# A change to a kernel

A Trainium2 kernel in Tile. Each change is traced through the code before it is run; then its result is given, and at the end why.

## The kernel

This version passes the check below.

~~~python
from contextlib import ExitStack
import concourse.bass as bass
import concourse.tile as tile
from concourse import mybir
from concourse.bass import ts
from concourse.masks import make_identity
from concourse._compat import with_exitstack
F32 = mybir.dt.float32
AF = mybir.ActivationFunctionType
ALU = mybir.AluOpType
AX = mybir.AxisListType
PSUM = bass.MemoryType.PSUM
DRAM = bass.MemoryType.DRAM
P = 128
T = 512
NB = T // P
EPS = 1e-5
NORM_MIN = 1e-12
TOP_K = 6
BIG = 1610612736.0
I32 = mybir.dt.int32
PAD = -1.2345678e33
GONE = -3.0e38
def alive(gen):
    try:
        next(gen)
    except StopIteration:
        return False
    return True
def rounds(k):
    for _ in range(k):
        yield
def beside(gens, gap):
    gens, going, wait = list(gens), [], 0
    while gens or going:
        going = [g for g in going if alive(g)]
        if gens and wait <= 0:
            g = gens.pop(0)
            wait = gap
            if alive(g):
                going.append(g)
        wait -= 1
        if gens or going:
            yield
@with_exitstack
def kernel_body(
    ctx: ExitStack,
    tc: tile.TileContext,
    x: bass.AP,
    w_in_t: bass.AP,
    w_conv: bass.AP,
    b_conv: bass.AP,
    w_dt_t: bass.AP,
    b_dt: bass.AP,
    w_bc_t: bass.AP,
    a_log: bass.AP,
    w_out_t: bass.AP,
    router_t: bass.AP,
    score_bias: bass.AP,
    gate_up_t: bass.AP,
    down_t: bass.AP,
    sh_gate_t: bass.AP,
    sh_up_t: bass.AP,
    sh_down_t: bass.AP,
    out: bass.AP,
):
    nc = tc.nc
    L, D = x.shape
    KD = D // P
    DI = w_dt_t.shape[0]
    M = DI // P
    G = M // 2
    NS = a_log.shape[1]
    TAPS = w_conv.shape[1]
    H = TAPS - 1
    SIZES = [T // 2] + [T] * (L // T - 1) + [T // 2]
    NC = len(SIZES)
    AT = [sum(SIZES[:c]) for c in range(NC)]
    E = router_t.shape[1]
    IS = sh_gate_t.shape[1]
    NSH = IS // P
    ID = D
    WT = D + 1
    RW = WT + E
    LANES = 2
    AHEAD = 2
    BANKS = 3
    SLOTS = (L - SIZES[-1]) * TOP_K // P + E - 1
    SLOTS += SLOTS % 2
    DUMMY = float(SLOTS * P)
    QC = -(-SLOTS // P)
    full = [max(0, (AT[c + 1] * TOP_K // P - (E - 1)) // 2 * 2) for c in range(NC - 1)]
    full[NC - 2] = SLOTS
    def blocks(c):
        return SIZES[c] // P
    const = ctx.enter_context(tc.tile_pool(name="const", bufs=1))
    stat = ctx.enter_context(tc.tile_pool(name="stat", bufs=1))
    q1 = ctx.enter_context(tc.tile_pool(name="q1", bufs=1))
    q2 = ctx.enter_context(tc.tile_pool(name="q2", bufs=2))
    dram = ctx.enter_context(tc.tile_pool(name="dram", bufs=2, space=DRAM))
    dr1 = ctx.enter_context(tc.tile_pool(name="dr1", bufs=1, space=DRAM))
    ps_m = ctx.enter_context(tc.tile_pool(name="ps_m", bufs=BANKS, space=PSUM))
    ctx.enter_context(tc.manual_schedule())
    held = [0]
    def room():
        while held[0] >= BANKS:
            yield
    def bank(name):
        held[0] += 1
        return ps_m.tile([P, T], F32, tag="mm", name=name)
    def free():
        held[0] -= 1
    threads = []
    def step():
        threads[:] = [g for g in threads if alive(g)]
    def drain(*gens):
        while any(g in threads for g in gens):
            step()
    ident = const.tile([P, P], F32, tag="ident", name="ident")
    make_identity(nc, ident)
    def normalize(rows, name):
        n = len(rows)
        mv = stat.tile([P, 16, 2], F32, tag="mv", name=f"mv_{name}")[:, :n]
        for b, row in enumerate(rows):
            st = stat.tile([P, 6], F32, tag="bn", name=f"bn_{name}_{b}", bufs=2)
            nc.vector.bn_stats(st, row)
            nc.vector.bn_aggr(mv[:, b, :], st)
        rstd = stat.tile([P, 16], F32, tag="rstd", name=f"rstd_{name}")[:, :n]
        nc.vector.tensor_scalar_add(rstd, mv[:, :, 1], EPS)
        yield
        nc.scalar.activation(rstd, rstd, AF.Sqrt)
        yield
        nc.vector.reciprocal(rstd, rstd)
        shift = stat.tile([P, 16], F32, tag="shift", name=f"shift_{name}")[:, :n]
        nc.vector.scalar_tensor_tensor(
            shift, mv[:, :, 0], -1.0, rstd, ALU.mult, ALU.mult
        )
        yield
        for b, row in enumerate(rows):
            nc.scalar.activation(
                row, row, AF.Identity, bias=shift[:, b : b + 1], scale=rstd[:, b : b + 1]
            )
    def load_expert_constants():
        nc.sync.dma_start(rw, router_t.rearrange("(k p) e -> p k e", p=P))
        nc.sync.dma_start(sbias, score_bias.partition_broadcast(P))
        nc.sync.dma_start(sg_w, sh_gate_t.rearrange("(k p) i -> p k i", p=P))
        nc.sync.dma_start(su_w, sh_up_t.rearrange("(k p) i -> p k i", p=P))
        nc.sync.dma_start(sd_w, sh_down_t.rearrange("(k p) d -> p k d", p=P))
        nc.vector.tensor_scalar_mul(sd_w, sd_w, 0.5)
    rw = const.tile([P, KD, E], F32, tag="rw", name="rw")
    sbias = const.tile([P, E], F32, tag="sbias", name="sbias")
    sg_w = const.tile([P, KD, IS], F32, tag="sg_w", name="sg_w")
    su_w = const.tile([P, KD, IS], F32, tag="su_w", name="su_w")
    sd_w = const.tile([P, NSH, D], F32, tag="sd_w", name="sd_w")
    ones = const.tile([P, P], F32, tag="ones", name="ones")
    nc.vector.memset(ones, 1.0)
    upto = const.tile([P, P], F32, tag="upto", name="upto")
    nc.gpsimd.affine_select(
        upto, ones, pattern=[[1, P]], compare_op=ALU.is_ge, fill=0.0,
        base=0, channel_multiplier=-1,
    )
    rows_i = const.tile([P, L // P + 1], I32, tag="rows_i", name="rows_i")
    nc.gpsimd.iota(rows_i, pattern=[[P, L // P + 1]], base=0, channel_multiplier=1)
    place_i = const.tile([P, QC], I32, tag="place_i", name="place_i")
    nc.gpsimd.iota(place_i, pattern=[[P * P, QC]], base=0, channel_multiplier=P)
    place = const.tile([P, QC], F32, tag="place", name="place")
    nc.vector.tensor_copy(place, place_i)
    expert_i = const.tile([P, E], I32, tag="expert_i", name="expert_i")
    nc.gpsimd.iota(expert_i, pattern=[[1, E]], base=0, channel_multiplier=0)
    expert_no = const.tile([P, E], F32, tag="expert_no", name="expert_no")
    nc.vector.tensor_copy(expert_no, expert_i)
    rows_f = const.tile([P, L // P + 1], F32, tag="rows_f", name="rows_f")
    nc.vector.tensor_copy(rows_f, rows_i)
    blank = const.tile([P, RW], F32, tag="blank", name="blank")
    nc.vector.memset(blank, 0.0)
    nc.vector.tensor_copy(blank[:, ID : ID + 1], rows_f[:, L // P : L // P + 1])
    run = const.tile([P, E], F32, tag="run", name="run")
    given = const.tile([P, E], F32, tag="given", name="given")
    done = const.tile([P, E], F32, tag="done", name="done")
    opened = const.tile([P, E], F32, tag="opened", name="opened")
    total = const.tile([P, 2], F32, tag="total", name="total")
    lst = const.tile([P, 2, QC], F32, tag="lst", name="lst")
    for t in (run, given, done, opened, total, lst):
        nc.vector.memset(t, 0.0)
    xs = dr1.tile([(SLOTS + 1) * P, RW], F32, tag="xs", name="xs")
    acc = [dr1.tile([L + P, D], F32, tag=f"acc{i}", name=f"acc_{i}") for i in range(LANES)]
    def blanked():
        cuts = list(range(0, SLOTS, 16)) + [SLOTS + 1]
        for lo, hi in zip(cuts[:-1], cuts[1:]):
            nc.scalar.dma_start(
                xs[lo * P : hi * P, :].rearrange("(j p) f -> p j f", p=P),
                blank.unsqueeze(1).to_broadcast([P, hi - lo, RW]),
            )
            yield
        for i in range(LANES):
            lo = 0 if i else L // P
            nc.scalar.dma_start(
                acc[i][lo * P :, :].rearrange("(j p) f -> p j f", p=P),
                blank[:, :D].unsqueeze(1).to_broadcast([P, L // P + 1 - lo, D]),
            )
            yield
    row_of, x1T_of, hms_of, puts_of = {}, {}, {}, {}
    z_done, copied = set(), set()
    puts, reads, adds = [], [], []
    def prepare(c):
        nb, Tc = blocks(c), SIZES[c]
        row = row_of[c]
        x1T = q1.tile([P, KD, T], F32, tag="x1T", name=f"x1T_{c}")
        prob = stat.tile([P, NB, E], F32, tag="prob", name=f"prob_{c}")[:, :nb]
        mask = stat.tile([P, NB, E], F32, tag="mask", name=f"mask_{c}")[:, :nb]
        hms = []
        x1T_of[c], hms_of[c] = x1T, hms
        def turned(k):
            yield from room()
            pt = bank(f"pt_{c}_{k}")
            for b in range(nb):
                nc.tensor.transpose(pt[:, ts(b, P)], row[:, b, ts(k, P)], ident)
            yield
            nc.scalar.copy(x1T[:, k, :Tc], pt[:, :Tc])
            free()
        yield from beside([turned(k) for k in range(KD)], 1)
        nc.scalar.copy(
            row[:, :nb, ID : ID + 1],
            rows_f[:, AT[c] // P : AT[c] // P + nb].unsqueeze(2),
        )
        yield
        yield from room()
        pr = bank(f"pr_{c}")
        lg = pr[:, : nb * E].rearrange("p (b e) -> p b e", e=E)
        for b in range(nb):
            for k in range(KD):
                nc.tensor.matmul(
                    lg[:, b, :], x1T[:, k, ts(b, P)], rw[:, k, :],
                    start=(k == 0), stop=(k == KD - 1),
                )
        yield
        mx = stat.tile([P, NB], F32, tag="mx", name=f"mx_{c}")[:, :nb]
        nc.vector.tensor_reduce(mx, lg, AX.X, ALU.max)
        nc.vector.tensor_sub(prob, lg, mx.unsqueeze(2).to_broadcast([P, nb, E]))
        free()
        yield
        nc.scalar.activation(prob, prob, AF.Exp)
        yield
        sm = stat.tile([P, NB], F32, tag="sm", name=f"sm_{c}")[:, :nb]
        nc.vector.tensor_reduce(sm, prob, AX.X, ALU.add)
        nc.vector.reciprocal(sm, sm)
        nc.vector.tensor_mul(prob, prob, sm.unsqueeze(2).to_broadcast([P, nb, E]))
        score = stat.tile([P, NB, E + 2], F32, tag="score", name=f"score_{c}")[:, :nb]
        left = stat.tile([P, NB, E + 2], F32, tag="left", name=f"left_{c}")[:, :nb]
        top = stat.tile([P, NB, 8], F32, tag="top", name=f"top_{c}")[:, :nb]
        nc.vector.memset(score[:, :, E:], PAD)
        nc.vector.tensor_add(
            score[:, :, :E], prob, sbias.unsqueeze(1).to_broadcast([P, nb, E])
        )
        for b in range(nb):
            nc.vector.max(top[:, b, :], score[:, b, :E])
        nc.vector.memset(top[:, :, TOP_K:], PAD)
        yield
        for b in range(nb):
            nc.vector.match_replace(left[:, b, :], top[:, b, :], score[:, b, :], GONE)
        nc.vector.tensor_tensor(mask, left[:, :, :E], score[:, :, :E], ALU.not_equal)
        nc.vector.tensor_mul(prob, mask, prob)
        sm = stat.tile([P, NB], F32, tag="psm", name=f"psm_{c}")[:, :nb]
        nc.vector.tensor_reduce(sm, prob, AX.X, ALU.add)
        nc.vector.tensor_scalar(sm, sm, NORM_MIN, 2.0, ALU.max, ALU.mult)
        nc.vector.reciprocal(sm, sm)
        nc.vector.tensor_mul(
            row[:, :nb, WT:RW], prob, sm.unsqueeze(2).to_broadcast([P, nb, E])
        )
        if c < NC - 1:
            yield from ranked(c, mask)
        def shared(i):
            yield from room()
            pg = bank(f"spg_{c}_{i}")
            for k in range(KD):
                nc.tensor.matmul(
                    pg[:, :Tc], sg_w[:, k, ts(i, P)], x1T[:, k, :Tc],
                    start=(k == 0), stop=(k == KD - 1),
                )
            yield
            gt = q1.tile([P, T], F32, tag="sg", name=f"sg_{c}_{i}")[:, :Tc]
            nc.scalar.activation(gt, pg[:, :Tc], AF.Tanh, scale=0.5)
            yield
            hm = q2.tile([P, T], F32, tag="shm", name=f"shm_{c}_{i}")[:, :Tc]
            nc.vector.scalar_tensor_tensor(hm, gt, 1.0, pg[:, :Tc], ALU.add, ALU.mult)
            free()
            yield from room()
            pu = bank(f"spu_{c}_{i}")
            for k in range(KD):
                nc.tensor.matmul(
                    pu[:, :Tc], su_w[:, k, ts(i, P)], x1T[:, k, :Tc],
                    start=(k == 0), stop=(k == KD - 1),
                )
            yield
            yield
            nc.vector.tensor_mul(hm, hm, pu[:, :Tc])
            free()
            hms.append(hm)
        for i in range(NSH):
            yield from shared(i)
        if c == NC - 1:
            return
        for h in range(nb // 2):
            yield
            yield from room()
            po = bank(f"spo_{c}_{h}").rearrange("p (b d) -> p b d", d=D)
            for b in range(2):
                for i in range(NSH):
                    nc.tensor.matmul(
                        po[:, b, :], hms[i][:, ts(2 * h + b, P)], sd_w[:, i, :],
                        start=(i == 0), stop=(i == NSH - 1),
                    )
            yield
            yield
            base = q1.tile([P, 2, D], F32, tag="base", name=f"base_{c}_{h}")
            nc.vector.tensor_add(base, po, row[:, 2 * h : 2 * h + 2, :D])
            free()
            yield
            lo = AT[c] + 2 * h * P
            i = nc.sync.dma_start(
                acc[0][lo : lo + 2 * P, :].rearrange("(b p) d -> p b d", p=P), base
            )
            for j in adds:
                tc.declare_no_dep(i.ins, j, reason="rows of earlier chunks")
    def ranked(c, mask):
        nb = blocks(c)
        at = stat.tile([P, NB, 8], I32, tag="at", name=f"at_{c}")[:, :nb]
        def sm_tile(what, shape=None):
            return stat.tile(shape or [P, E], F32, tag=what, name=f"{what}_{c}")
        before = sm_tile("before", [P, NB, E])[:, :nb]
        nc.vector.tensor_copy(before[:, 0, :], run)
        for b in range(1, nb):
            nc.vector.tensor_add(before[:, b, :], before[:, b - 1, :], mask[:, b - 1, :])
        nc.vector.tensor_add(run, before[:, nb - 1, :], mask[:, nb - 1, :])
        yield
        yield from room()
        pk = bank(f"pk_{c}")
        flat = pk[:, : nb * E]
        pc = pk[:, NB * E : NB * E + E]
        nc.tensor.matmul(
            flat, upto, mask.rearrange("p b e -> p (b e)"), start=True, stop=False
        )
        nc.tensor.matmul(
            flat, ones, before.rearrange("p b e -> p (b e)"), start=False, stop=True
        )
        nc.tensor.matmul(pc, ones, run, start=True, stop=True)
        yield
        yield
        up, down = sm_tile("up"), sm_tile("down")
        half = (P - 1) / 2.0
        nc.vector.tensor_scalar(up, pc, half, BIG, ALU.add, ALU.add)
        nc.vector.tensor_scalar_add(up, up, -BIG)
        if c < NC - 2:
            nc.vector.tensor_scalar(down, pc, -half, BIG, ALU.add, ALU.add)
            nc.vector.tensor_scalar_add(down, down, -BIG)
        else:
            nc.vector.tensor_copy(down, up)
        new, end, start = sm_tile("new"), sm_tile("end"), sm_tile("start")
        nc.vector.tensor_sub(new, up, given)
        nc.vector.tensor_tensor_scan(
            end, ones[:, :E], new, total[:, 0:1], ALU.mult, ALU.add
        )
        nc.vector.tensor_sub(start, end, new)
        off, delta = sm_tile("off"), sm_tile("delta")
        nc.vector.tensor_sub(off, start, given)
        nc.vector.scalar_tensor_tensor(
            delta, opened, float(P), start, ALU.add, ALU.subtract
        )
        key = sm_tile("key", [P, NB, E])[:, :nb]
        pk3 = flat.rearrange("p (b e) -> p b e", e=E)
        def wide(t):
            return t.unsqueeze(1).to_broadcast([P, nb, E])
        nc.vector.tensor_tensor(key, pk3, wide(given), ALU.is_le)
        nc.vector.tensor_mul(key, key, wide(delta))
        nc.vector.tensor_add(key, key, wide(off))
        nc.vector.tensor_add(key, key, pk3)
        nc.vector.tensor_mul(key, key, mask)
        free()
        best = sm_tile("best", [P, NB, 8])[:, :nb]
        for b in range(nb):
            nc.vector.max(best[:, b, :], key[:, b, :])
        nc.vector.tensor_scalar_add(at, best, -1.0)
        threads.append(copies(c, at))
        yield
        part, fin = sm_tile("part"), sm_tile("fin")
        nc.vector.tensor_sub(part, given, done)
        nc.vector.tensor_sub(fin, down, done)
        fend, fstart = sm_tile("fend"), sm_tile("fstart")
        nc.vector.tensor_tensor_scan(
            fend, ones[:, :E], fin, total[:, 1:2], ALU.mult, ALU.add
        )
        nc.vector.tensor_sub(fstart, fend, fin)
        base, first = sm_tile("base_e"), sm_tile("first")
        nc.vector.tensor_sub(base, start, part)
        nc.vector.scalar_tensor_tensor(
            base, base, -DUMMY, fstart, ALU.add, ALU.subtract
        )
        nc.vector.scalar_tensor_tensor(first, part, 0.0, delta, ALU.is_gt, ALU.mult)
        hot, one, val = (sm_tile(w, [P, QC, E]) for w in ("hot", "one", "val"))
        for q in range(QC):
            at_q = place[:, q : q + 1]
            nc.vector.tensor_scalar(one[:, q, :], fend, at_q, None, ALU.is_le)
            nc.vector.scalar_tensor_tensor(
                hot[:, q, :], fstart, at_q, one[:, q, :], ALU.is_le, ALU.subtract
            )
            nc.vector.scalar_tensor_tensor(
                one[:, q, :], fstart, at_q, hot[:, q, :], ALU.is_equal, ALU.mult
            )
            nc.vector.scalar_tensor_tensor(
                val[:, q, :], base, at_q, hot[:, q, :], ALU.add, ALU.mult
            )
        def wide_q(t):
            return t.unsqueeze(1).to_broadcast([P, QC, E])
        nc.vector.tensor_mul(one, one, wide_q(first))
        nc.vector.tensor_add(val, val, one)
        nc.vector.tensor_mul(hot, hot, wide_q(expert_no))
        got = sm_tile("got", [P, 2, QC])
        nc.vector.tensor_reduce(got[:, 0, :], val, AX.X, ALU.add)
        nc.vector.tensor_reduce(got[:, 1, :], hot, AX.X, ALU.add)
        nc.vector.tensor_add(lst, lst, got)
        li = stat.tile([P, 2, QC], I32, tag="li", name=f"li_{c}")
        nc.vector.tensor_scalar_add(li[:, 0, :], lst[:, 0, :], DUMMY)
        nc.vector.tensor_copy(li[:, 1, :], lst[:, 1, :])
        moved = sm_tile("moved")
        nc.vector.scalar_tensor_tensor(
            moved, end, -float(P), opened, ALU.add, ALU.subtract
        )
        nc.vector.scalar_tensor_tensor(moved, new, 0.0, moved, ALU.is_gt, ALU.mult)
        nc.vector.tensor_add(opened, opened, moved)
        nc.vector.tensor_copy(given, up)
        nc.vector.tensor_copy(done, down)
        nc.vector.tensor_copy(total[:, 0:1], end[:, E - 1 : E])
        nc.vector.tensor_copy(total[:, 1:2], fend[:, E - 1 : E])
        yield
        order = dram.tile([2, QC * P], I32, tag="order", name=f"order_{c}")
        with nc.allow_non_contiguous_dma(reason="two short lists"):
            nc.sync.dma_start(order.rearrange("v (q p) -> p v q", p=P), li)
        order_of[c] = order
    def copies(c, at):
        row, n = row_of[c], 0
        for b in range(blocks(c)):
            for k in range(TOP_K):
                yield
                n += 1
                if n % 3 == 0:
                    yield
                i = nc.gpsimd.indirect_dma_start(
                    out=xs,
                    out_offset=bass.IndirectOffsetOnAxis(ap=at[:, b, k : k + 1], axis=0),
                    in_=row[:, b, :],
                    in_offset=None,
                )
                for j in puts:
                    tc.declare_no_dep(i.ins, j, reason="rows of their own")
                for j in reads:
                    tc.declare_no_dep(i.ins, j, reason="rows of full tiles")
                puts.append(i.ins)
                puts_of.setdefault(c, []).append(i.ins.name)
        copied.add(c)
    order_of, values = {}, {}
    def behind_puts(ins, c):
        reads.append(ins)
        for j in puts:
            if j.name not in puts_of[c]:
                tc.declare_no_dep(ins, j, reason="rows of full tiles")
        for name in puts_of[c]:
            tc.add_manual_dep(
                ins, name,
                mybir.DependencyInfo(mybir.DependencyClass.Sync, mybir.DependencyReason.DATA),
                reason="rows of this chunk",
            )
    def loaded(c, j):
        both = c == NC - 2
        weights_by = nc.scalar if both else nc.sync
        if (j - (full[c - 1] if c else 0)) % 4 == 0:
            n = min(4, full[c] - j)
            v = [
                nc.values_load_multi_w_load_instructions(
                    order_of[c][w : w + 1, j : j + n],
                    engines=[mybir.EngineType.SP]
                    + ([mybir.EngineType.Activation] if both and w else []),
                    min_val=0, max_val=most,
                    skip_runtime_bounds_check_because="the lists hold rows and experts",
                )[1]
                for w, most in enumerate((SLOTS * P, E - 1))
            ]
            for i in range(n):
                values[j + i] = v[0][i], v[1][i]
        xt = q2.tile([P, 2, D + 1], F32, tag="xt", name=f"xt_{j}", bufs=3)
        wt = q2.tile([P, 2], F32, tag="wt", name=f"wt_{j}", bufs=5)
        gu, dn = [], []
        for i in range(2):
            r, e = values[j + i]
            a = nc.sync.dma_start(xt[:, i, :], xs[bass.ds(r, P), : D + 1])
            with nc.allow_non_contiguous_dma(reason="one weight a row"):
                b = nc.sync.dma_start(
                    wt[:, i : i + 1], xs[bass.ds(r, P), bass.ds(e + WT, 1)]
                )
            behind_puts(a.ins, c)
            behind_puts(b.ins, c)
            t = q2.tile([P, KD, 2 * P], F32, tag="gu", name=f"gu_{j + i}", bufs=6)
            weights_by.dma_start(
                t, gate_up_t[bass.ds(e, 1), :, :].rearrange("o (k p) i -> p (o k) i", p=P)
            )
            gu.append(t)
            t = q2.tile([P, D], F32, tag="dn", name=f"dn_{j + i}", bufs=8)
            weights_by.dma_start(t, down_t[bass.ds(e, 1), :, :].rearrange("o p d -> p (o d)"))
            dn.append(t)
        return xt, wt, gu, dn
    def pair(j, xt, wt, gu, dn):
        yield from room()
        pt = bank(f"pt_{j}")
        pt4 = pt.rearrange("p (i k t) -> p i k t", i=2, k=KD)
        for i in range(2):
            for k in range(KD):
                nc.tensor.transpose(pt4[:, i, k, :], xt[:, i, ts(k, P)], ident)
        yield
        xT = q2.tile([P, 2, KD, P], F32, tag="xsT", name=f"xsT_{j}")
        nc.scalar.copy(xT.rearrange("p i k t -> p (i k t)"), pt)
        free()
        no = q2.tile([P, 2], I32, tag="no", name=f"no_{j}", bufs=5)
        nc.scalar.copy(no, xt[:, :, D])
        yield
        yield from room()
        pg = bank(f"pg_{j}").rearrange("p (h i t) -> p h i t", h=2, i=2)
        for h in range(2):
            for i in range(2):
                for k in range(KD):
                    nc.tensor.matmul(
                        pg[:, h, i, :], gu[i][:, k, ts(h, P)], xT[:, i, k, :],
                        start=(k == 0), stop=(k == KD - 1),
                    )
        yield
        gt = q2.tile([P, 2, P], F32, tag="gt", name=f"gt_{j}")
        nc.scalar.activation(gt, pg[:, 0, :, :], AF.Tanh, scale=0.5)
        yield
        hm = q2.tile([P, 2, P], F32, tag="hm", name=f"hm_{j}")
        nc.vector.scalar_tensor_tensor(gt, gt, 1.0, pg[:, 0, :, :], ALU.add, ALU.mult)
        nc.vector.tensor_mul(hm, gt, pg[:, 1, :, :])
        free()
        yield
        yield from room()
        po = bank(f"po_{j}").rearrange("p (i d) -> p i d", i=2)
        for i in range(2):
            nc.tensor.matmul(po[:, i, :], hm[:, i, :], dn[i], start=True, stop=True)
        yield
        yt = q2.tile([P, 2, D], F32, tag="yt", name=f"yt_{j}")
        for i in range(2):
            nc.scalar.mul(yt[:, i, :], po[:, i, :], wt[:, i : i + 1])
        free()
        yield
        for i in range(2):
            yield
            a = nc.gpsimd.indirect_dma_start(
                out=acc[i % LANES],
                out_offset=bass.IndirectOffsetOnAxis(ap=no[:, i : i + 1], axis=0),
                in_=yt[:, i, :],
                in_offset=None,
                compute_op=ALU.add,
            )
            adds.append(a.ins)
    def tiles(c, gap):
        while c not in copied:
            yield
        js = list(range(full[c - 1] if c else 0, full[c], 2))
        st, going = {}, []
        for i in range(len(js) + AHEAD if js else 0):
            if i < len(js):
                st[i] = loaded(c, js[i])
            k = i - AHEAD
            if 0 <= k < len(js):
                g = pair(js[k], *st.pop(k))
                going.append(g)
                threads.append(g)
            yield from rounds(gap)
        while any(g in threads for g in going):
            yield
    with ExitStack() as c1:
        wp = c1.enter_context(tc.tile_pool(name="w1", bufs=1))
        p1 = c1.enter_context(tc.tile_pool(name="p1", bufs=1))
        p2 = c1.enter_context(tc.tile_pool(name="p2", bufs=2))
        p3 = c1.enter_context(tc.tile_pool(name="p3", bufs=3))
        ps_y = c1.enter_context(tc.tile_pool(name="ps_y", bufs=1, space=PSUM))
        ps_a = c1.enter_context(tc.tile_pool(name="ps_a", bufs=3, space=PSUM))
        x_in = {}
        def load_x(c):
            t = p1.tile([P, NB, D], F32, tag="x", name=f"x_{c}")[:, : blocks(c)]
            nc.sync.dma_start(
                t, x[AT[c] : AT[c] + SIZES[c], :].rearrange("(b p) d -> p b d", p=P)
            )
            x_in[c] = t
        wcv = wp.tile([P, M, TAPS], F32, tag="wcv", name="wcv")
        nc.scalar.dma_start(wcv, w_conv.rearrange("(m p) k -> p m k", p=P))
        load_x(0)
        w_in = wp.tile([P, KD, 2 * DI], F32, tag="w_in", name="w_in")
        nc.sync.dma_start(w_in, w_in_t.rearrange("(k p) o -> p k o", p=P))
        bcv = wp.tile([P, M], F32, tag="bcv", name="bcv")
        bdt = wp.tile([P, M], F32, tag="bdt", name="bdt")
        with nc.allow_non_contiguous_dma(reason="two small vectors"):
            nc.scalar.dma_start(bcv, b_conv.rearrange("(m p) -> p m", p=P))
            nc.scalar.dma_start(bdt, b_dt.rearrange("(m p) -> p m", p=P))
        aneg = wp.tile([P, M, NS], F32, tag="aneg", name="aneg")
        nc.scalar.dma_start(aneg, a_log.rearrange("(m p) n -> p m n", p=P))
        w_bc = wp.tile([P, M, 2 * NS], F32, tag="w_bc", name="w_bc")
        nc.sync.dma_start(w_bc, w_bc_t.rearrange("(k p) o -> p k o", p=P))
        w_dt = wp.tile([P, M, DI], F32, tag="w_dt", name="w_dt")
        nc.sync.dma_start(w_dt, w_dt_t.rearrange("(k p) o -> p k o", p=P))
        taps = wp.tile([P, M, TAPS, P], F32, tag="taps", name="taps")
        for m in range(M):
            for k in range(TAPS):
                nc.vector.tensor_scalar_mul(taps[:, m, k, :], ident, wcv[:, m, k : k + 1])
        nc.scalar.activation(aneg, aneg, AF.Exp)
        nc.vector.tensor_scalar_mul(aneg, aneg, -1.0)
        w_out = wp.tile([P, M, D], F32, tag="w_out", name="w_out")
        nc.sync.dma_start(w_out, w_out_t.rearrange("(k p) o -> p k o", p=P))
        xin = wp.tile([P, M, H + T], F32, tag="xin", name="xin")
        nc.vector.memset(xin[:, :, :H], 0.0)
        hlast = wp.tile([P, NS, M], F32, tag="hlast", name="hlast")
        nc.vector.memset(hlast, 0.0)
        xT_of, u_of, z_of, dt_of, bcd_of, y_of = {}, {}, {}, {}, {}, {}
        b_of, c_of, du_of, h_of, hc_of = {}, {}, {}, {}, {}
        gated = set()
        def front(c, gap):
            nb, Tc = blocks(c), SIZES[c]
            xT = p2.tile([P, KD, T], F32, tag="xT", name=f"xT_{c}")
            xT_of[c] = xT
            def turned(k):
                yield from room()
                pt = bank(f"pxt_{c}_{k}")
                for b in range(nb):
                    nc.tensor.transpose(pt[:, ts(b, P)], x_in[c][:, b, ts(k, P)], ident)
                yield
                nc.scalar.copy(xT[:, k, :Tc], pt[:, :Tc])
                free()
            yield from beside([turned(k) for k in range(KD)], 1)
            if c + 1 < NC:
                load_x(c + 1)
            if c:
                last = SIZES[c - 1]
                nc.gpsimd.tensor_copy(xin[:, :, 0:H], xin[:, :, last : last + H])
            yield
            u = p2.tile([P, M, T], F32, tag="u", name=f"u_{c}")[:, :, :Tc]
            u_of[c] = u
            def projected(m):
                yield from room()
                px = bank(f"px_{c}_{m}")[:, :Tc]
                for k in range(KD):
                    nc.tensor.matmul(
                        px, w_in[:, k, ts(m, P)], xT[:, k, :Tc],
                        start=(k == 0), stop=(k == KD - 1),
                    )
                yield
                nc.scalar.copy(xin[:, m, H : H + Tc], px)
                free()
                yield
                yield from room()
                pv = bank(f"pv_{c}_{m}")[:, :Tc]
                for k in range(TAPS):
                    nc.tensor.matmul(
                        pv, taps[:, m, k, :], xin[:, m, k : k + Tc],
                        start=(k == 0), stop=(k == TAPS - 1),
                    )
                yield
                nc.scalar.activation(u[:, m, :], pv, AF.Identity, bias=bcv[:, m : m + 1])
                free()
            yield from beside([projected(m) for m in range(M)], gap)
            if c:
                yield from gate(c - 1)
            yield
            nc.scalar.activation(u, u, AF.Silu)
            if c:
                nc.scalar.activation(z_of[c - 1], z_of[c - 1], AF.Silu)
                gated.add(c - 1)
            yield
            yield from room()
            pb = bank(f"pb_{c}")[:, :Tc]
            for k in range(M):
                nc.tensor.matmul(
                    pb[: 2 * NS, :], w_bc[:, k, :], u[:, k, :],
                    start=(k == 0), stop=(k == M - 1),
                )
            yield
            bc = p2.tile([2 * NS, T], F32, tag="bc", name=f"bc_{c}", bufs=1)[:, :Tc]
            nc.scalar.copy(bc, pb[: 2 * NS, :])
            free()
            dt = p2.tile([P, M, T], F32, tag="dt", name=f"dt_{c}")[:, :, :Tc]
            e = p1.tile([P, M, T], F32, tag="e", name=f"e_{c}")[:, :, :Tc]
            dt_of[c] = dt
            def stepped(m):
                yield from room()
                pd = bank(f"pd_{c}_{m}")[:, :Tc]
                for k in range(M):
                    nc.tensor.matmul(
                        pd, w_dt[:, k, ts(m, P)], u[:, k, :],
                        start=(k == 0), stop=(k == M - 1),
                    )
                yield
                nc.scalar.activation(dt[:, m, :], pd, AF.Relu, bias=bdt[:, m : m + 1])
                nc.scalar.activation(e[:, m, :], pd, AF.Abs, bias=bdt[:, m : m + 1])
                free()
                yield
                nc.scalar.activation(e[:, m, :], e[:, m, :], AF.Exp, scale=-1.0)
                w = q1.tile([P, T], F32, tag="sg", name=f"w_{c}_{m}")[:, :Tc]
                nc.scalar.add(w, e[:, m, :], 1.0)
                yield
                nc.vector.scalar_tensor_tensor(
                    w, w, 1.0, e[:, m, :], ALU.subtract, ALU.subtract
                )
                nc.vector.tensor_sub(dt[:, m, :], dt[:, m, :], w)
            yield
            bcd = dram.tile([2 * NS, T], F32, tag="bcd", name=f"bcd_{c}")[:, :Tc]
            nc.sync.dma_start(bcd, bc)
            bcd_of[c] = bcd
            yield from beside([stepped(m) for m in range(M)], gap)
            yield
            nc.scalar.activation(e, e, AF.Ln, bias=1.0)
            yield
            for m in range(M):
                yield
                nc.vector.tensor_add(dt[:, m, :], dt[:, m, :], e[:, m, :])
                nc.vector.tensor_mul(u[:, m, :], u[:, m, :], dt[:, m, :])
        def gate(c):
            while c - 1 not in z_done and c:
                yield
            z = p1.tile([P, NB, DI], F32, tag="z", name=f"z_{c}")[:, : blocks(c)]
            z_of[c] = z
            def projected(b):
                yield from room()
                pz = bank(f"pz_{c}_{b}")
                for k in range(KD):
                    nc.tensor.matmul(
                        pz, xT_of[c][:, k, ts(b, P)], w_in[:, k, DI:],
                        start=(k == 0), stop=(k == KD - 1),
                    )
                yield
                nc.scalar.copy(z[:, b, :], pz)
                free()
            yield from beside([projected(b) for b in range(blocks(c))], 1)
        def last_gate():
            yield from gate(NC - 1)
            yield
            nc.scalar.activation(z_of[NC - 1], z_of[NC - 1], AF.Silu)
            gated.add(NC - 1)
        def tail(c):
            nb = blocks(c)
            row = q1.tile([P, NB, RW], F32, tag="row", name=f"row_{c}")
            row_of[c] = row
            nc.sync.dma_start(
                row[:, :nb, :D],
                x[AT[c] : AT[c] + SIZES[c], :].rearrange("(b p) d -> p b d", p=P),
            )
            while (c, G - 1) not in multiplied:
                yield
            z = z_of[c]
            def turned(b, gts):
                yield from room()
                pg = bank(f"pgt_{c}_{b}")
                for k in range(M):
                    nc.tensor.transpose(pg[:, ts(k, P)], z[:, b, ts(k, P)], ident)
                yield
                gt = q2.tile([P, T], F32, tag="shm", name=f"gyt_{c}_{b}")
                nc.scalar.copy(gt, pg)
                free()
                gts[b] = gt
            for h in range(nb // 2):
                gts = {}
                yield from beside([turned(b, gts) for b in (2 * h, 2 * h + 1)], 1)
                yield
                yield from room()
                po = bank(f"px1_{c}_{h}").rearrange("p (b d) -> p b d", d=D)
                for b in range(2):
                    for k in range(M):
                        nc.tensor.matmul(
                            po[:, b, :], gts[2 * h + b][:, ts(k, P)], w_out[:, k, :],
                            start=(k == 0), stop=(k == M - 1),
                        )
                if h == nb // 2 - 1:
                    z_done.add(c)
                yield
                yield
                part = row[:, 2 * h : 2 * h + 2, :D]
                nc.vector.tensor_add(part, po, part)
                free()
            yield from normalize([row[:, b, :D] for b in range(nb)], f"a{c}")
            yield
            yield from prepare(c)
        units = [
            (c, g, n, i) for c in range(NC) for g in range(G) for n in range(NS)
            for i in range(2)
        ]
        PER = G * NS * 2
        def load_bc(s, which):
            if s >= len(units) // 2:
                return
            c, g, n, _ = units[2 * s]
            t = p3.tile(
                [P, T], F32, tag="bc"[which] + "b", name=f"{'bc'[which]}b_{c}_{g}_{n}"
            )[:, : SIZES[c]]
            nc.sync.dma_start(
                t, bcd_of[c][2 * n + which : 2 * n + which + 1, :].partition_broadcast(P)
            )
            (c_of if which else b_of)[s] = t
        def du_at(q):
            if q >= len(units):
                return
            c, g, n, i = units[q]
            du = p3.tile([P, T], F32, tag="du", name=f"du_{q}", bufs=6)[:, : SIZES[c]]
            nc.gpsimd.tensor_mul(du, u_of[c][:, 2 * g + i, :], b_of[q // 2])
            du_of[q] = du
        def exp_at(q):
            if q >= len(units):
                return
            c, g, n, i = units[q]
            m = 2 * g + i
            h = ps_a.tile([P, T], F32, tag="h", name=f"h_{q}")[:, : SIZES[c]]
            nc.scalar.activation(
                h, dt_of[c][:, m, :], AF.Exp, scale=aneg[:, m, n : n + 1]
            )
            h_of[q] = h
        def keep(q):
            c, g, n, i = units[q]
            if c + 1 < NC:
                m = 2 * g + i
                nc.scalar.copy(hlast[:, n, m : m + 1], h_of[q][:, SIZES[c] - 1 : SIZES[c]])
        pending, multiplied = [], set()
        def summed(q):
            c, g, n, i = units[q]
            nb = blocks(c)
            if n == 0 and i == 0:
                y_of[c, g] = [
                    ps_y.tile([P, 2, DI // G], F32, tag=f"y{h}", name=f"y_{c}_{g}_{h}")
                    for h in range(nb // 2)
                ]
            hc = hc_of.pop(q)
            for b in range(nb):
                nc.tensor.matmul(
                    y_of[c, g][b // 2][:, b % 2, ts(i, P)], hc[:, ts(b, P)], ident,
                    start=(n == 0 and i == 0 and b % 2 == 0),
                    stop=(n == NS - 1 and i == 1 and b % 2 == 1),
                    is_transpose=True,
                )
        def multiply(c, g):
            assert c in gated
            for h, y in enumerate(y_of.pop((c, g))):
                part = z_of[c][:, 2 * h : 2 * h + 2, ts(g, DI // G)]
                nc.vector.tensor_mul(part, y, part)
            multiplied.add((c, g))
        threads.append(front(0, 1))
        blanks = blanked()
        while threads:
            step()
            alive(blanks)
        load_bc(0, 0)
        load_bc(0, 1)
        load_bc(1, 0)
        for q in range(4):
            du_at(q)
        load_bc(1, 1)
        load_bc(2, 0)
        load_bc(3, 0)
        exp_at(0)
        exp_at(1)
        load_expert_constants()
        for q, (c, g, n, i) in enumerate(units):
            if q % PER == 0:
                mains = []
                if c == 0:
                    mains.append(blanks)
                else:
                    mains.append(tail(c - 1))
                if c + 1 < NC:
                    mains.append(front(c + 1, 2))
                else:
                    mains.append(last_gate())
                if 2 <= c:
                    threads.append(tiles(c - 2, 4))
                if c == NC - 1:
                    threads.append(tiles(NC - 2, 4))
                threads.extend(mains)
            if i == 0:
                load_bc(q // 2 + 2, 1)
            if q:
                keep(q - 1)
            exp_at(q + 2)
            du_at(q + 4)
            if i == 0:
                load_bc(q // 2 + 4, 0)
            h = h_of.pop(q) if c + 1 == NC else h_of[q]
            m = 2 * g + i
            nc.vector.tensor_tensor_scan(
                h, h, du_of.pop(q), hlast[:, n, m : m + 1], ALU.mult, ALU.add
            )
            hc = p3.tile([P, T], F32, tag="hc", name=f"hc_{q}", bufs=6)[:, : SIZES[c]]
            nc.vector.tensor_mul(hc, h, c_of[q // 2])
            hc_of[q] = hc
            if q and n == 0 and i == 0:
                while pending:
                    summed(pending.pop(0))
                over = units[q - 1][:2]
            pending.append(q)
            if q > 1 and n == 0 and i == 1:
                multiply(*over)
            while pending and pending[0] <= q - 3:
                summed(pending.pop(0))
            step()
            if q % PER == PER - 6:
                drain(*mains)
        while pending:
            summed(pending.pop(0))
        step()
        multiply(NC - 1, G - 1)
        last_tail = tail(NC - 1)
        threads.append(last_tail)
        drain(last_tail)
    f2 = ctx.enter_context(tc.tile_pool(name="f2", bufs=2))
    f3 = ctx.enter_context(tc.tile_pool(name="f3", bufs=3))
    ps_o = ctx.enter_context(tc.tile_pool(name="ps_o", bufs=1, space=PSUM))
    ps_g = ctx.enter_context(tc.tile_pool(name="ps_g", bufs=3, space=PSUM))
    EG = 4
    last = NC - 1
    nb, Tc = blocks(last), SIZES[last]
    row, x1T, hms = row_of[last], x1T_of[last], hms_of[last]
    sums = [ps_o.tile([P, T], F32, tag=f"o{b}", name=f"o_{b}")[:, :D] for b in range(nb)]
    columns, through = {}, []
    def weights():
        yield from room()
        pw = bank("pw")
        for b in range(nb):
            nc.tensor.transpose(pw[:E, ts(b, P)], row[:, b, WT:RW], ident)
        yield
        ct = f2.tile([E, T], F32, tag="ct", name="ct", bufs=1)[:, :Tc]
        nc.scalar.copy(ct, pw[:E, :Tc])
        free()
        yield
        cd = dram.tile([E, T], F32, tag="cd", name="cd", bufs=1)[:, :Tc]
        nc.sync.dma_start(cd, ct)
        yield
        for e in range(0, E, EG):
            cb = f2.tile([P, EG, T // 2], F32, tag="cb", name=f"cb_{e}", bufs=8)
            nc.sync.dma_start(cb, cd[e : e + EG, :].partition_broadcast(P))
            for i in range(EG):
                columns[e + i] = cb[:, i, :]
            yield
    def second(hm, w, first, final):
        for b in range(nb):
            nc.tensor.matmul(sums[b], hm[:, ts(b, P)], w, start=first, stop=final)
    def expert(e, gu, dn):
        while e not in columns:
            yield
        yield from room()
        pg = ps_g.tile([P, T], F32, tag="g", name=f"pg_all_{e}")[:, :Tc]
        pu = bank(f"pu_all_{e}")[:, :Tc]
        for h, p in enumerate((pg, pu)):
            for k in range(KD):
                nc.tensor.matmul(
                    p, gu[:, k, ts(h, P)], x1T[:, k, :Tc],
                    start=(k == 0), stop=(k == KD - 1),
                )
        yield
        g = f3.tile([P, Tc], F32, tag="g", name=f"g_all_{e}")
        nc.scalar.activation(g, pg, AF.Tanh, scale=0.5)
        yield
        nc.vector.scalar_tensor_tensor(g, g, 1.0, pg, ALU.add, ALU.mult)
        nc.vector.tensor_mul(g, g, columns[e])
        hm = f3.tile([P, Tc], F32, tag="hm", name=f"hm_all_{e}")
        nc.vector.tensor_mul(hm, g, pu)
        free()
        yield
        through.append(e)
        second(hm, dn, False, len(through) == E)
    def dense():
        w = {}
        for i in range(NSH):
            second(hms[i], sd_w[:, i, :], i == 0, False)
        for e in range(E + 3):
            if e < E:
                gu = f3.tile([P, KD, 2 * P], F32, tag="gud", name=f"gu_all_{e}", bufs=5)
                nc.sync.dma_start(gu, gate_up_t[e].rearrange("(k p) i -> p k i", p=P))
                dn = f3.tile([P, D], F32, tag="dnd", name=f"dn_all_{e}", bufs=7)
                nc.sync.dma_start(dn, down_t[e])
                w[e] = gu, dn
            if e >= 3:
                g = expert(e - 3, *w.pop(e - 3))
                threads.append(g)
                for _ in range(8 if any(t in threads for t in rest) else 2):
                    yield
                    if not any(t in threads for t in rest):
                        break
        while g in threads:
            yield
        yield
        o = f2.tile([P, NB, D], F32, tag="last", name="out_last", bufs=1)[:, :nb]
        for b in range(nb):
            nc.vector.tensor_add(o[:, b, :], sums[b], row[:, b, :D])
        yield from normalize([o[:, b, :] for b in range(nb)], f"f{last}")
        yield
        nc.sync.dma_start(
            out[AT[last] :, :].rearrange("(b p) d -> p b d", p=P), o
        )
    def finish(cs):
        while any(t in threads for t in rest):
            yield
        loads = []
        for c in cs:
            t = [
                f2.tile([P, NB, D], F32, tag=f"out{i}", name=f"out_{c}_{i}", bufs=4)
                for i in range(LANES)
            ]
            for i in range(LANES):
                nc.sync.dma_start(
                    t[i][:, : blocks(c)],
                    acc[i][AT[c] : AT[c] + SIZES[c], :].rearrange("(b p) d -> p b d", p=P),
                )
            loads.append(t)
            yield
        rows = []
        for c, t in zip(cs, loads):
            yield
            a, b = (v[:, : blocks(c)] for v in t)
            nc.vector.tensor_add(a, a, b)
            rows += [a[:, b, :] for b in range(blocks(c))]
        yield from normalize(rows, f"f{cs[0]}")
        yield
        for c, t in zip(cs, loads):
            nc.sync.dma_start(
                out[AT[c] : AT[c] + SIZES[c], :].rearrange("(b p) d -> p b d", p=P),
                t[0][:, : blocks(c)],
            )
    def finishes():
        for lo in range(0, last, 4):
            yield from finish(list(range(lo, min(lo + 4, last))))
    rest = [t for t in threads]
    threads += [weights(), dense(), finishes()]
    while threads:
        step()
def kernel(**inputs):
    import numpy as np
    import concourse.bacc as _bacc
    import concourse.tile as _tile
    from concourse import mybir as _mybir
    from concourse.bass_utils import run_bass_kernel_spmd as _run
    a = {k: np.asarray(v) for k, v in inputs.items()}
    x = a["L0_attn_x"]
    w_bc = np.stack([a["L0_attn_W_B"], a["L0_attn_W_C"]], axis=1)
    w_bc = w_bc.reshape(-1, w_bc.shape[-1])
    ins = {
        "x": x.reshape(-1, x.shape[-1]),
        "w_in_t": a["L0_attn_W_in"].T,
        "w_conv": a["L0_attn_W_conv"][:, 0, :],
        "b_conv": a["L0_attn_b_conv"],
        "w_dt_t": a["L0_attn_W_dt"].T,
        "b_dt": a["L0_attn_b_dt"],
        "w_bc_t": w_bc.T,
        "a_log": a["L0_attn_A_log"],
        "w_out_t": a["L0_attn_W_out"].T,
        "router_t": a["L0_ffn_router_weight"].T,
        "score_bias": a["L0_ffn_e_score_bias"],
        "gate_up_t": a["L0_ffn_gate_up_proj"].transpose(0, 2, 1),
        "down_t": a["L0_ffn_down_proj"].transpose(0, 2, 1),
        "sh_gate_t": a["L0_ffn_shared_gate_w"].T,
        "sh_up_t": a["L0_ffn_shared_up_w"].T,
        "sh_down_t": a["L0_ffn_shared_down_w"].T,
    }
    nc = _bacc.Bacc("TRN2", target_bir_lowering=False, num_devices=1)
    arrays, args = {}, []
    for name, v in ins.items():
        v = np.ascontiguousarray(v)
        arrays[f"in_{name}_dram"] = v
        args.append(
            nc.dram_tensor(
                f"in_{name}_dram", v.shape, _mybir.dt.from_np(v.dtype), kind="ExternalInput"
            ).ap()
        )
    shape = ins["x"].shape
    args.append(
        nc.dram_tensor(
            "out_0_dram", shape, _mybir.dt.from_np(np.dtype("float32")), kind="ExternalOutput"
        ).ap()
    )
    with _tile.TileContext(nc) as tc:
        kernel_body(tc, *args)
    r = _run(nc, [arrays], core_ids=[0])
    return r.results[0]["out_0_dram"].reshape(x.shape)
~~~

## The check

Each version is built for the chip and then run in the instruction-level simulator with its race detector on. The run must end, and the outputs must be finite and agree with the reference within bounds. A version can fail by a data race, a semaphore race, a deadlock, NaN or inf, wrong values, a read of memory that it has not written, or a refusal by the build. The simulator fills memory that was never written with NaN and refuses most reads of bytes that still belong to an earlier tile. Tile gives a tile its slot at its first write; tiles of one tag take their slots in the order in which the code first writes them, while other ready work may be reordered; a deadlock over slots is found when the kernel is built.

## Change 1, to the kernel above

~~~diff
--- before.py
+++ after.py
@@ -120,18 +120,18 @@
     make_identity(nc, ident)
     def normalize(rows, name):
         n = len(rows)
-        mv = stat.tile([P, 16, 2], F32, tag="mv", name=f"mv_{name}")[:, :n]
+        mv = stat.tile([P, 16, 2], F32, tag="mv", name=f"mv_{name}", bufs=2)[:, :n]
         for b, row in enumerate(rows):
             st = stat.tile([P, 6], F32, tag="bn", name=f"bn_{name}_{b}", bufs=2)
             nc.vector.bn_stats(st, row)
             nc.vector.bn_aggr(mv[:, b, :], st)
-        rstd = stat.tile([P, 16], F32, tag="rstd", name=f"rstd_{name}")[:, :n]
+        rstd = stat.tile([P, 16], F32, tag="rstd", name=f"rstd_{name}", bufs=2)[:, :n]
         nc.vector.tensor_scalar_add(rstd, mv[:, :, 1], EPS)
         yield
         nc.scalar.activation(rstd, rstd, AF.Sqrt)
         yield
         nc.vector.reciprocal(rstd, rstd)
-        shift = stat.tile([P, 16], F32, tag="shift", name=f"shift_{name}")[:, :n]
+        shift = stat.tile([P, 16], F32, tag="shift", name=f"shift_{name}", bufs=2)[:, :n]
         nc.vector.scalar_tensor_tensor(
             shift, mv[:, :, 0], -1.0, rstd, ALU.mult, ALU.mult
         )
@@ -200,7 +200,7 @@
             )
             yield
     row_of, x1T_of, hms_of, puts_of = {}, {}, {}, {}
-    z_done, copied = set(), set()
+    z_done, copied, turned_out = set(), set(), set()
     puts, reads, adds = [], [], []
     def prepare(c):
         nb, Tc = blocks(c), SIZES[c]
@@ -471,14 +471,14 @@
             )
     def loaded(c, j):
         both = c == NC - 2
-        weights_by = nc.scalar if both else nc.sync
+        rows_by = nc.scalar if both else nc.sync
         if (j - (full[c - 1] if c else 0)) % 4 == 0:
             n = min(4, full[c] - j)
             v = [
                 nc.values_load_multi_w_load_instructions(
                     order_of[c][w : w + 1, j : j + n],
                     engines=[mybir.EngineType.SP]
-                    + ([mybir.EngineType.Activation] if both and w else []),
+                    + ([mybir.EngineType.Activation] if both else []),
                     min_val=0, max_val=most,
                     skip_runtime_bounds_check_because="the lists hold rows and experts",
                 )[1]
@@ -491,20 +491,20 @@
         gu, dn = [], []
         for i in range(2):
             r, e = values[j + i]
-            a = nc.sync.dma_start(xt[:, i, :], xs[bass.ds(r, P), : D + 1])
+            a = rows_by.dma_start(xt[:, i, :], xs[bass.ds(r, P), : D + 1])
             with nc.allow_non_contiguous_dma(reason="one weight a row"):
-                b = nc.sync.dma_start(
+                b = rows_by.dma_start(
                     wt[:, i : i + 1], xs[bass.ds(r, P), bass.ds(e + WT, 1)]
                 )
             behind_puts(a.ins, c)
             behind_puts(b.ins, c)
             t = q2.tile([P, KD, 2 * P], F32, tag="gu", name=f"gu_{j + i}", bufs=6)
-            weights_by.dma_start(
+            nc.sync.dma_start(
                 t, gate_up_t[bass.ds(e, 1), :, :].rearrange("o (k p) i -> p (o k) i", p=P)
             )
             gu.append(t)
             t = q2.tile([P, D], F32, tag="dn", name=f"dn_{j + i}", bufs=8)
-            weights_by.dma_start(t, down_t[bass.ds(e, 1), :, :].rearrange("o p d -> p (o d)"))
+            nc.sync.dma_start(t, down_t[bass.ds(e, 1), :, :].rearrange("o p d -> p (o d)"))
             dn.append(t)
         return xt, wt, gu, dn
     def pair(j, xt, wt, gu, dn):
@@ -520,6 +520,7 @@
         free()
         no = q2.tile([P, 2], I32, tag="no", name=f"no_{j}", bufs=5)
         nc.scalar.copy(no, xt[:, :, D])
+        turned_out.add(j)
         yield
         yield from room()
         pg = bank(f"pg_{j}").rearrange("p (h i t) -> p h i t", h=2, i=2)
@@ -562,9 +563,13 @@
     def tiles(c, gap):
         while c not in copied:
             yield
+        if c == NC - 2:
+            yield from rounds(6)
         js = list(range(full[c - 1] if c else 0, full[c], 2))
         st, going = {}, []
         for i in range(len(js) + AHEAD if js else 0):
+            while i > 2 and i < len(js) and js[i - 3] not in turned_out:
+                yield
             if i < len(js):
                 st[i] = loaded(c, js[i])
             k = i - AHEAD
@@ -735,7 +740,7 @@
                 yield
                 nc.scalar.copy(z[:, b, :], pz)
                 free()
-            yield from beside([projected(b) for b in range(blocks(c))], 1)
+            yield from beside([projected(b) for b in range(blocks(c))], 2)
         def last_gate():
             yield from gate(NC - 1)
             yield
@@ -869,13 +874,13 @@
                 else:
                     mains.append(tail(c - 1))
                 if c + 1 < NC:
-                    mains.append(front(c + 1, 2))
+                    mains.append(front(c + 1, 3))
                 else:
                     mains.append(last_gate())
                 if 2 <= c:
                     threads.append(tiles(c - 2, 4))
                 if c == NC - 1:
-                    threads.append(tiles(NC - 2, 4))
+                    threads.append(tiles(NC - 2, 3))
                 threads.extend(mains)
             if i == 0:
                 load_bc(q // 2 + 2, 1)
~~~

### Trace

1. The diff, in order.
 - `normalize`: `mv`, `rstd`, `shift` go to `bufs=2` (128 + 64 + 64 more bytes a partition before padding).
 - A new set `turned_out`.
 - `loaded`: for c = NC-2 the `xt`/`wt` row loads move from SP to ACT and the `gu`/`dn` loads from ACT to SP; both lists are now loaded into registers of both engines.
 - `pair`: `turned_out.add(j)` after the copy into `no`.
 - `tiles`: six idle rounds for c = NC-2, and a wait on `js[i - 3]`.
 - `gate` gap 1 to 2, `front(c + 1, ...)` gap 2 to 3, `tiles(NC - 2, ...)` gap 4 to 3.

2. Shapes. `pt4` splits 512 columns into i=2, k=KD, t=128, so KD=2 and D=256. `pz` is a full bank written from `w_in[:, k, DI:]`, so DI=512, M=4, G=2. NS is not printed; step 6 bounds it.

3. `normalize`. Each tag is used only here, always with the same shape, and every column read (`[:, :n]`) is written by `bn_aggr` or `tensor_scalar_add`. A second slot can only loosen waits. The growth is small and the SBUF total cannot be formed.

4. Registers. Is a value used on an engine that did not load it? For c = NC-2, ACT uses `r` for `xt` and both `r` and `e` for `wt`; SP uses `e` for the weights. `[mybir.EngineType.SP] + ([mybir.EngineType.Activation] if both else [])` covers both lists. For other chunks `rows_by` is `nc.sync` and only SP is needed. The operands are plain DRAM to SBUF copies with no cast, which the Trainium skill's DMA page permits from ACT.

5. Do the row loads on ACT still follow the puts of earlier chunks? `behind_puts` adds edges only from `puts_of[c]` and removes the others, yet a tile of chunk NC-2 may hold rows put by NC-3. Formerly SP had already waited for those puts when issuing the loads of `tiles(NC-3)`. ACT issues none of those loads. There is a chain: NC-3 put, SP wait, `xt` DMA, PE transpose, then `nc.scalar.copy(xT..., pt)` on ACT, which waits for PE. If those copies precede the NC-2 loads on ACT, the order holds. Timing is counted in step 8. The order lists are DRAM tiles whose write is tracked, so ACT's register loads wait for it. No later chunk makes puts, since `ranked` is skipped for NC-1.

6. Assertion `assert c in gated`. `multiply(c, 0)` runs at offset 2·NS+1, with that many steps done. Old count: `turned` ends in step 3, `projected` starts at 4, 6, 8, 10 and ends at 13; `gate` starts at 13..16 and ends at 17; `gated.add` is in step 18. Under NS=8 only 17 steps would have passed and the passing version would have failed, so NS exceeds 8; 16 fits, and gives 33 steps. New count: `projected` at 4, 7, 10, 13, ending at 16; `z_done` comes in about step 10; `gate` at 16, 18, 20, 22, ending at 23; `gated.add` in step 24. Nine steps remain for bank waits. Front precedes the pairs in `threads`, so a freed bank usually reaches it quickly. The last chunk reaches `gated` near step 14.

7. Does a slower front miss another deadline? `pb` is at 25, `bcd_of` at 27, `stepped` at 27, 30, 33, 36, ending at 39, and the end is near 45. `load_bc(q // 2 + 4, 0)` first needs the next chunk's `bcd_of` at offset 56, and `drain(*mains)` at 58 precedes `du_at` at 60 and `exp_at` at 62. The `sg` slot is shared with `shared`: each writer on ACT waits for a VectorE read emitted one step later, and no VectorE instruction ahead of that read waits for ACT work behind the writer. That closes.

8. Slots of `xt` (3). The load on ACT for pair i reuses the slot of pair i-3, whose readers include the ACT copy `nc.scalar.copy(no, xt[:, :, D])`. A load emitted before that copy would wait on its own queue for ever. `while i > 2 and i < len(js) and js[i - 3] not in turned_out: yield` tests exactly that copy: i=3 tests js[0], the last i tests js[-4]. For i=0..2 the previous owners belong to `tiles(NC-3)`. There, twelve pairs at gap 4 place the last pair's start near step 53 of the last chunk and its copy near 54. For NC-2: `z_done` about 10, normalization to 16, `prepare` and `ranked` to about 29, then 24 puts with 8 extra yields, so `copied` is near 61 and six rounds make 68. The copies are emitted well before. This also orders the chain of step 5.

9. Slots of `wt` (5). The load on ACT for pair k+5 reuses a slot last read by `nc.scalar.mul(yt[:, i, :], po[:, i, :], wt[:, i : i + 1])`, also ACT; no explicit guard covers it. Is the multiply always emitted first? Pair k starts at iteration k+2, time 3k+6, in that same step because the list being walked grows. Transposes are at 3k+6, `pg` at 3k+8, `hm` at 3k+10, `po` at 3k+11, the multiply at 3k+12. The load of k+5 is at 3k+15: three steps of slack.

10. Can bank waits use that slack? Holds per pair are `pt` for one step, `pg` for two, `po` for one. At period 3 the pairs together need at most 2 of 3 banks. `last_tail` holds at most one at a time, `turned` freeing before its next starts. In the dense phase an expert holds one bank for two steps in every eight, and `pw` one bank for one step. Delays of about a step are possible; three for an older pair, which polls before younger ones, are not seen. A stalled `pt` of pair k+2 would also hold the load back through `turned_out`.

11. SP side. `gu` (6 slots) waits for the `pg` matmuls of pair i-3 and `dn` (8 slots) for the `po` of pair i-4. Those depend on `xT` and `hm`; for their slots, the ACT loads of pair i ahead of the ACT instructions need PE transposes, copies and multiplies already emitted. No cycle appears. `turned_out` cannot starve, since pair i-3 was started at iteration i-1.

12. Weighing. The riskiest new access is the ACT-issued `xt`/`wt` load: the `xt` side is closed by the `js[i - 3] not in turned_out` line, the put ordering by the ACT copy of `xT` in `tiles(NC-3)`, and the `wt` side by three counted steps. The remaining doubt is a build-time deadlock over `wt`, or the `gated` assertion under heavier bank contention than counted. The forecast is a pass.

Verdict before the run: it passes the check (chance of passing: 85 in 100).

### Result

The version passed the check. It also gave the right result on a Trainium2 chip.

## Why change 1 passed

A near version deadlocked:

~~~text
DeadlockException: Deadlock detected!
Tile mv_f8_18826 (needed by I-18829, InstBNStatsAggregate from kernel.py::127) is waiting for a slot of tag 'mv' of pool 'stat' (bufs=1); all of that tag's slots are held by mv_f4_18772.
If the tiles on a line above must be live at the same time, raise bufs= for their tag or give some of them another tag.
  line 1085, in kernel: with _tile.TileContext(nc) as tc:
~~~

From that version to this one:

~~~diff
--- before.py
+++ after.py
@@ -121,10 +121,10 @@
     def normalize(rows, name):
         n = len(rows)
-        mv = stat.tile([P, 16, 2], F32, tag="mv", name=f"mv_{name}")[:, :n]
+        mv = stat.tile([P, 16, 2], F32, tag="mv", name=f"mv_{name}", bufs=2)[:, :n]
         for b, row in enumerate(rows):
             st = stat.tile([P, 6], F32, tag="bn", name=f"bn_{name}_{b}", bufs=2)
             nc.vector.bn_stats(st, row)
             nc.vector.bn_aggr(mv[:, b, :], st)
-        rstd = stat.tile([P, 16], F32, tag="rstd", name=f"rstd_{name}")[:, :n]
+        rstd = stat.tile([P, 16], F32, tag="rstd", name=f"rstd_{name}", bufs=2)[:, :n]
         nc.vector.tensor_scalar_add(rstd, mv[:, :, 1], EPS)
         yield
@@ -132,5 +132,5 @@
         yield
         nc.vector.reciprocal(rstd, rstd)
-        shift = stat.tile([P, 16], F32, tag="shift", name=f"shift_{name}")[:, :n]
+        shift = stat.tile([P, 16], F32, tag="shift", name=f"shift_{name}", bufs=2)[:, :n]
         nc.vector.scalar_tensor_tensor(
             shift, mv[:, :, 0], -1.0, rstd, ALU.mult, ALU.mult
~~~

`normalize` yields between writing `mv` and its last read. `bn_aggr` fills `mv`, `tensor_scalar_add` reads it, and two yields later `scalar_tensor_tensor` reads it again into `shift`, all on VectorE.

Two threads can be inside `normalize` together at the end: `dense()` under `f"f{last}"` and `finishes()` under `f"f{cs[0]}"`. `finishes()` runs its groups in turn and steps by four, so an `f8` caught behind `f4` is most likely `dense()` with `last` equal to 8.

In the near version `mv` has one slot. The message says `mv_f8_18826` waits in a `BNStatsAggregate` while `mv_f4_18772` holds it. Likely f8's `bn_aggr` stands on VectorE ahead of f4's read into `shift`. `tc.manual_schedule()` keeps VectorE's instructions in the order written, so the slot is never released. `rstd` would have the same shape: in that order f4's `reciprocal` follows f8's `tensor_scalar_add`.

With `name=f"mv_{name}", bufs=2` and the same on `rstd`, each live caller has a slot. Two suffice: `last_tail` is drained earlier and `finishes()` holds one at a time.

The starting kernel has one slot too. Likely only step timing kept the two callers apart there, since both the end of `rest` and the expert pace set when each arrives; that timing is not run here.

The trace in hindsight. The forecast was right, but its reasons missed the place that could break. Step 3, `A second slot can only loosen waits`, is true, yet it never asks which two callers of `normalize` overlap, and step 12 ranks `xt`, the put order and `wt` instead. Step 3 also leaves out that the columns of `shift` are written by `scalar_tensor_tensor`. Step 8 is false where it counts the puts from the end of `ranked`: without bank waits `threads.append(copies(c, at))` comes at step 26, so `copied` is at 58, not `near 61`, and the loads start at about 65. The order against step 54 still holds. The counts in steps 6, 7 and 9 recount correctly. Steps 6 to 8 rest on an NS inferred, not printed. The pass settles the doubts about `wt` slots and `gated` for this build.

To carry over. When a change retimes generator threads under `tc.manual_schedule()`, list the threads that can be inside one helper together, and check that each tag the helper keeps live across a `yield` has a slot for each of them, or that neither the access that frees a slot nor the work it needs stands on an engine behind the first write that waits for that slot.
